# A change to a kernel

A Trainium2 kernel in raw Bass. Each change is traced through the code before it is run; then its result is given, and at the end why.

## The kernel

This version passes the check below. Parts that the changes do not touch are left out, as marked.

~~~python
from contextlib import ExitStack
import numpy as np
import concourse.bass as bass
from concourse import mybir
F32 = mybir.dt.float32
BF16 = mybir.dt.bfloat16
I32 = mybir.dt.int32
U32 = mybir.dt.uint32
ALU = mybir.AluOpType
ACT = mybir.ActivationFunctionType
AX = mybir.AxisListType
P = 128
HEADS = 16
HEAD_DIM = 16
PAIRS = HEAD_DIM // 2
# ... lines 16 to 18 left out
GROUP = 4
TERMS = [(0, 0), (0, 1), (0, 2), (1, 0), (1, 1), (2, 0)]
TROWS = len(TERMS) * HEAD_DIM
MROWS = 3
class Seq:
    def __init__(self, c, q=None):
        self.c, self.q = c, q
        self.index = c if q is None else 2 * q + c
        self.parity = c % 2
    def plus(self, n):
        return Seq(self.c + n, self.q)
class Signal:
    def __init__(self, sem, per, primed=0):
        self.sem, self.per, self.primed = sem, per, primed
    def due(self, s, n):
        return s.q is not None or s.c * self.per + n > 0
    def at(self, s, n):
        value = s.c * self.per + n + self.primed
        assert value > 0, "nothing to wait for, or prime it"
        return value if s.q is None else s.index * self.per + (n + self.primed)
def tower(nc, x, weight, w_qk, w_v, w_o, w_gate, w_exp, rope, ident, identb, mask, tables, out):
    B, S, _ = out.shape
    DEPTH, D = weight.shape
    C = D // P
    T = S // P
    E = w_gate.shape[2]
    G = HEADS // GROUP
# ... lines 46 to 49 left out
    RT = 8
# ... lines 51 to 59 left out
    N1, N2 = len(U1), len(U2)
# ... lines 61 to 65 left out
    YB = (2, 3)
    with ExitStack() as ctx:
        def sb(name, shape, dt=F32):
            return ctx.enter_context(nc.sbuf_tensor(name, shape, dt))
        def signal(name, per, primed=0):
            return Signal(ctx.enter_context(nc.semaphore(name)), per, primed)
        wqk = sb("wqk", [P, C, 4, P])
        wv = sb("wv", [P, C, D])
        wo = sb("wo", [P, C, D])
# ... lines 75 to 77 left out
        idf = sb("idf", [P, P])
# ... lines 79 to 81 left out
        before = sb("before", [P, 2, P], BF16)
# ... lines 83 to 91 left out
        xn = sb("xn", [P, T, D])
        xnT = sb("xnT", [P, C, S])
        turn = sb("turn", [P, 4, S])
        qk = sb("qk", [P, 2, 2, S])
        parts = sb("parts", [P, 3, 2, 2, S], BF16)
        qs = [sb(f"qs{p}", [TROWS + MROWS, HEADS, S], BF16) for p in range(2)]
        ks = [sb(f"ks{p}", [TROWS + MROWS, HEADS, S], BF16) for p in range(2)]
        VN = T * HEADS * 2 * HEAD_DIM
        vbuf = sb("vbuf", [P, max(2 * VN, RT * W)])
        vaug = [vbuf[:, p * VN:(p + 1) * VN].rearrange("p (i h d) -> p i h d", i=T, h=HEADS)
                for p in range(2)]
        negm = sb("negm", [P, 2, T, GROUP])
        mrest = sb("mrest", [P, 2, T, GROUP])
        mparts = sb("mparts", [P, 2, T, MROWS, GROUP], BF16)
# ... lines 106 to 115 stand in the diff
        xr = sb("xr", [P, T, W])
        xn2 = xr[:, :, 0:D]
# ... lines 118 to 123 left out
        tw = turn[0:1, :, 0:NT * E]
        tn = qk[0:1, 0, :, :].rearrange("p a s -> p (a s)")[:, 0:8 * NT].rearrange("p (a n) -> p a n", n=NT)
# ... lines 126 to 132 stand in the diff
        consts = signal("front_consts", 0)
        consts2 = signal("later_consts", 0)
# ... lines 135 to 144 left out
        xt_rdy = signal("xT_ready", C)
        qk_ps = signal("qk_in_psum", 4)
        v_ps = signal("v_in_psum", 2)
        v_rdy = signal("v_ready", 2)
        turned = signal("rope_products", 8)
        roped = signal("rope_sums", 4)
        high = signal("high_parts", 2)
        less = signal("rests", 2)
        middle = signal("middle_parts", 2)
        low = signal("low_parts", 2)
        stacked = signal("stacked", 16 * 4 * len(TERMS))
# ... lines 156 to 159 left out
        mt_ps = signal("maxT_in_psum", G)
        mt_rdy = signal("maxT_ready", G)
        m_in = [signal(f"max_rows_in{p}", 16 * G // 2) for p in range(2)]
        s2_ps = signal("scoresT_in_psum", A2)
        exped = signal("exp_done", A2)
# ... lines 165 to 174 stand in the diff
        xn2_rdy = signal("xn2_ready", T)
        x2_ps = signal("x2T_in_psum", C)
        x2_rdy = signal("x2T_ready", C)
        g_ps = signal("gates_in_psum", 1, 1)
# ... lines 179 to 181 left out
        r_step = signal("route_step", 6, 1)
# ... lines 183 to 191 left out
        y_ps = signal("y_in_psum", RT, 2)
        y_rdy = signal("y_ready", RT, 2)
        y_out = [signal(f"y{u}_scattered", 16) for u in range(RT)]
        waited = signal("waited", 0)
# ... lines 196 to 212 left out
            return probs[:, k % RING, 0:n * w].rearrange("p (h w) -> p h w", w=w)
        def value(sig, rd, n):
# ... lines 215 to 220 stand in the diff
        def tile_no(rd, u):
            return rd[0] * RT + u if rd[1] is None else rd[1] * RT + (rd[0] * RT + u)
        def later_tiles(engine, tile):
# ... lines 224 to 228 left out
        def misc(m):
            return MB + m % 2
        @block.sync
        def _(sp):
            sp.dma_start(ids_all[:, 0:B, :], x).then_inc(ids_in.sem, 16)
            for dst, src in ((idf, ident), (wqk, w_qk), (trig, rope), (wv, w_v)):
                sp.dma_start(dst[:], src).then_inc(consts.sem, 16)
            for dst, src in ((idb, identb), (causal, mask[0]), (rank, mask[1]),
                             (before, tables[0]), (cnt, tables[1]), (tok, tables[2]), (tab, tables[3]), (wg, w_gate)):
# ... lines 238 to 257 stand in the diff
                sp.wait_ge(rows_in.sem, rows_in.at(f, 16 * T))
                sp.dma_start(res[f.parity][:, :, :], emb[f.parity][:, :, :]).then_inc(res_in.sem, 16)
# ... lines 260 to 287 stand in the diff
                    sp.wait_ge(routed.sem, routed.at(b, 16 * T))
                    sp.sem_inc(xr_free.sem, 1)
            schedule(sp, start, body, lambda s: None)
            def load(rd, u):
                row = sp.value_load(tiles[0:1, 0, bass.ds(tile_no(rd, u), 1)], min_val=0, max_val=E * CAP)
                if rd != (0, None):
                    sp.wait_ge(y_out[u].sem, value(y_out[u], rd, 0))
                sp.dma_start(xin[:, u, :], routed_rows[bass.ds(row, P), :]).then_inc(tile_in[u].sem, 16)
            sp.wait_ge(ta_step.sem, N_TA)
# ... lines 297 to 302 stand in the diff
                    sp.dma_start(routed_rows[E * CAP:E * CAP + P, :], pad).then_inc(padded.sem, 16)
                if n == NA - 3:
                    sp.wait_ge(tb_step.sem, 2)
                    for e in range(E // 2):
                        pad_rows(sp, e)
                load((n // RT, None), n % RT)
            sp.wait_ge(routed.sem, B * routed.per)
            sp.wait_ge(padded.sem, 16 * (E + 1))
            sp.wait_ge(tb_step.sem, N_TB)
            later_tiles(sp, load)
            for u in range(RT):
                sp.wait_ge(y_out[u].sem, NT // RT * 16)
        @block.gpsimd
        def _(pool):
# ... lines 317 to 338 left out
            def rope_sum(f, t, eo):
                pool.wait_ge(turned.sem, turned.at(f, 4 * t + eo + 3))
                if t == 0:
                    if low.due(f, 0):
                        pool.wait_ge(low.sem, low.at(f, 0))
                nc.gpsimd.tensor_tensor(qk[:, t, eo, :], turn[:, 2 * eo, :], turn[:, 2 * eo + 1, :],
                                        ALU.add if eo else ALU.subtract).then_inc(roped.sem, 1)
# ... lines 346 to 361 left out
            def base_tile(k, i):
                pool.wait_ge(xn2_rdy.sem, xn2_rdy.at(k, i + 1))
                nc.gpsimd.tensor_tensor(xr[:, i, D:2 * D], h2[:, i, :], xn2[:, i, :],
                                        ALU.add).then_inc(base.sem, 1)
            def route(k, i):
                if i == 0:
                    pool.wait_ge(p_rdy.sem, p_rdy.at(k, 1))
                    pool.wait_ge(base.sem, base.at(k, T))
                    pool.sem_inc(waited.sem, 1)
                nc.gpsimd.indirect_dma_start(
                    out=routed_rows, in_=xr[:, i, :], in_offset=None,
                    out_offset=bass.IndirectOffsetOnAxis(ap=pos[:, 1, i:i + 1].bitcast(U32), axis=0),
                    bounds_check=E * CAP - 1, oob_is_err=False).then_inc(routed.sem, 16)
            def start(s):
                f, n = s.plus(1), s.plus(2)
                for m in (f, n):
# ... lines 378 to 386 stand in the diff
                    mask_unit(s, t // N2, t % N2)
                    if not last:
# ... lines 389 to 392 left out
                            gather(n, t - 1)
                        if t in (6, 7):
# ... lines 395 to 416 stand in the diff
                nc.gpsimd.indirect_dma_start(
                    out=out_rows, in_=y[:, u, :], in_offset=None,
                    out_offset=bass.IndirectOffsetOnAxis(ap=xin[:, u, 2 * D:2 * D + 1].bitcast(U32), axis=0),
                    bounds_check=B * S - 1, oob_is_err=False).then_inc(y_out[u].sem, 16)
# ... lines 421 to 434 left out
        def _(act):
            def copy(dst, src, done):
                nc.scalar.activation(dst, src, ACT.Copy).then_inc(done.sem, 1)
            def xT(n, c):
# ... lines 439 to 452 stand in the diff
                    act.wait_ge(stacked.sem, stacked.at(f, 0))
                copy(parts[:, 0, t, :, :], qk[:, t, :, :], high)
            def middle_part(f, t):
                act.wait_ge(less.sem, less.at(f, t + 1))
                copy(parts[:, 1, t, :, :], qk[:, t, :, :], middle)
            def max_row(s, g, bank):
                act.wait_ge(mt_ps.sem, mt_ps.at(s, g + 1))
                used = m_in[g % 2]
                if used.due(s, 16 * (g // 2)):
                    act.wait_ge(used.sem, used.at(s, 16 * (g // 2)))
                copy(mrow[:, g % 2, :], ps[0:MROWS * GROUP, bank, 0:S // 2].bitcast(BF16), mt_rdy)
            def exp_unit(s, g, k):
# ... lines 465 to 469 left out
                if pv_done.due(s, last_use):
                    act.wait_ge(pv_done.sem, pv_done.at(s, last_use))
                nc.scalar.activation(probs[:, n % RING, 0:w], ps[:, S2B + n % 2, 0:w], ACT.Exp,
# ... lines 473 to 492 stand in the diff
                xT(f, 1)
                act.wait_ge(s_init.sem, N_INIT)
                for t in range(2):
# ... lines 496 to 501 stand in the diff
                xT(n, 0)
                xT(n, 1)
            def body(s, first, last):
                f, n = s.plus(1), s.plus(2)
                for t in range(A2):
                    g, k = t // N2, t % N2
                    exp_unit(s, g, k)
                    if k == 3 and not (first and g == 0):
                        out_T(s if g else s.plus(-1), (g - 1) % G)
                    if k == 5 and g < G - 1:
                        max_row(s, g + 1, misc((2, 8, 13)[g]))
                    if not last:
                        if t == 8:
# ... lines 515 to 535 stand in the diff
                copy(xinT[:, u % 2, :, :].rearrange("p c n -> p (c n)"), ps[:, u % 2, 0:D], xi_rdy)
            def tiles_T(a, b):
                for n in range(a, b):
                    tile_T((n // RT, None), n % RT)
            def end(s):
# ... lines 541 to 551 stand in the diff
                act.wait_ge(tb_step.sem, 2)
                for x_ in range(E // 2):
                    pad_rows(act, E // 2 + x_)
                    tiles_T(13 + x_, 14 + x_)
# ... lines 556 to 559 left out
        def _(dve):
            for p in range(2):
                nc.vector.memset(vaug[p], 1.0).then_inc(s_init.sem, 1)
            for sig in (n_step[1], r_step, h2_rdy, y_rdy):
                dve.sem_inc(sig.sem, sig.primed)
# ... lines 565 to 612 left out
            def products(f, t, x_):
                dve.wait_ge(qk_ps.sem, qk_ps.at(f, 2 * t + x_ + 1))
                if roped.due(f, 2 * t):
                    dve.wait_ge(roped.sem, roped.at(f, 2 * t))
                for eo in range(2):
                    nc.vector.tensor_tensor(turn[:, 2 * eo + x_, :], ps[:, misc(4 * t + x_), :],
                                            trig[:, (eo + x_) % 2, :], ALU.mult).then_inc(turned.sem, 1)
# ... lines 620 to 627 left out
            def split_max(s, g):
                dve.wait_ge(s1_max.sem, s1_max.at(s, (g + 1) * N1))
# ... lines 630 to 634 left out
                nc.vector.tensor_tensor(r, m, q[:, :, 0, :], ALU.subtract).then_inc(m_step.sem, 1)
                dve.wait_ge(m_step.sem, m_step.at(s, 3 * g + 2))
# ... lines 637 to 657 stand in the diff
                dve.wait_ge(res_in.sem, res_in.at(k, 16))
# ... lines 659 to 665 stand in the diff
            def choose(s):
                k = s.plus(-1)
                dve.wait_ge(g_ps.sem, g_ps.at(k, 1))
                sc = ps[:, misc(18), 0:T * E].rearrange("p (i e) -> p i e", e=E)
# ... lines 670 to 683 left out
            def positions(s):
# ... lines 685 to 689 left out
                bank = misc(18)
# ... lines 691 to 697 left out
                nc.vector.tensor_tensor(slot[:, 1, :, :], slot[:, 0, :, :], onehot[:, :, :], ALU.mult)\
                    .then_inc(r_step.sem, 1)
                dve.wait_ge(r_step.sem, r_step.at(k, 5))
                nc.vector.tensor_reduce(pos[:, 0, :], slot[:, 1, :, :], AX.X, ALU.add).then_inc(r_step.sem, 1)
                dve.wait_ge(r_step.sem, r_step.at(k, 6))
# ... lines 703 to 706 left out
            def start(s):
                f, n = s.plus(1), s.plus(2)
                for piece in range(11):
                    front_norm(f, piece)
                dve.wait_ge(consts.sem, 16 * N_CONST)
# ... lines 712 to 717 stand in the diff
                                            ALU.subtract).then_inc(less.sem, 1)
                for t in range(2):
                    dve.wait_ge(middle.sem, middle.at(f, t + 1))
                    nc.vector.tensor_tensor(parts[:, 2, t, :, :], qk[:, t, :, :], parts[:, 1, t, :, :],
                                            ALU.subtract).then_inc(low.sem, 1)
                dve.wait_ge(consts2.sem, 16 * N_CONST2)
# ... lines 724 to 729 left out
            def body(s, first, last):
                f, b, n = s.plus(1), s.plus(-1), s.plus(2)
                for t in range(A1):
                    if not last or t + LEAD < A1:
                        maximum(*ahead(s, t))
                    if t % N1 == 3 and not (last and t // N1 == G - 1):
                        split_max(*ahead(s, t)[0:2])
# ... lines 737 to 761 stand in the diff
            starts = cut(0, E)
            fills = cut(E, 32)
# ... lines 764 to 835 left out
            def tile_sum(rd, u):
                dve.wait_ge(y_ps.sem, value(y_ps, rd, u + 1))
                nc.vector.tensor_tensor(y[:, u, :], ps[:, YB[u % 2], 0:D], xin[:, u, D:2 * D],
                                        ALU.add).then_inc(y_rdy.sem, 1)
            def tile_sums(a, b):
                for n in range(a, b):
                    tile_sum((n // RT, None), n % RT)
# ... lines 843 to 849 stand in the diff
                residual(e, 1)
                for piece in range(11):
                    back_norm(s, piece)
                    if piece in (1, 3, 5, 7, 8, 9):
# ... lines 854 to 862 left out
                tile_sums(14, NA)
            schedule(dve, start, body, end)
# ... lines 865 to 871 stand in the diff
                for i in range(T):
                    mm = pe.transpose(ps[:, bank, i * P:(i + 1) * P], src[:, i, c * P:(c + 1) * P], idf[:, :])
                mm.then_inc(done.sem, 1)
            def turn_xn(n, c):
                pe.wait_ge(xn_rdy.sem, xn_rdy.at(n, T))
                turn_rows(xn, misc(23 + 2 * c), c, xt_ps)
            def project_qk(f, n, c):
                mm = pe.matmul(ps[:, misc((0, 1, 4, 5)[n]), :], wqk[:, c, n, :], xnT[:, c, :],
                               start=(c == 0), stop=(c == C - 1))
                if c == C - 1:
                    mm.then_inc(qk_ps.sem, 1)
            def tokens_by(src, w, bank, tile, done):
                for c in range(C):
                    mm = pe.matmul(ps[:, bank, tile % 2 * D:(tile % 2 + 1) * D], src[:, c, tile * P:(tile + 1) * P],
                                   w[:, c, :], start=(c == 0), stop=(c == C - 1))
                if tile % 2:
                    mm.then_inc(done.sem, 1)
            def turn_max(s, g, bank):
                pe.wait_ge(m_rdy.sem, m_rdy.at(s, g + 1))
                view = ps[0:MROWS * GROUP, bank, 0:S // 2].bitcast(BF16)
                for i in range(T):
# ... lines 893 to 903 stand in the diff
                w = (i + 1) * P
                bank = S1B + at % 3
                if at == 0:
                    pe.wait_ge(stacked.sem, stacked.at(s, stacked.per))
# ... lines 908 to 911 left out
                for x_ in range(n):
# ... lines 913 to 915 left out
                    mm = pe.matmul(ps[:, bank, (x_ + 1) * w - P:(x_ + 1) * w], idb[:, :],
                                   causal[:, :], start=False, stop=True)
                mm.then_inc(s1_ps.sem, 1)
            def pass2_unit(s, g, k):
# ... lines 920 to 926 left out
                for x_ in range(n):
                    hd = g * GROUP + h0 + x_
                    mm = pe.matmul(ps[:, S2B + at % 2, x_ * w:(x_ + 1) * w],
# ... lines 930 to 932 left out
            def pv(s, g, j):
# ... lines 934 to 939 left out
                for k in units:
                    _, h0, nh = U2[k]
                    pr = p_unit(g * N2 + k, U2[k])
                    for x_ in range(nh):
                        hh = h0 + x_
                        mm = pe.matmul(ps[32 * hh:32 * hh + 32, PVB, j * P:S],
                                       vaug[s.parity][:, j, g * GROUP + hh, :], pr[:, x_, :],
                                       start=(j == 0), stop=(j == T - 1))
                    mm.then_inc(pv_done.sem, 1)
            def gates(s):
                k = s.plus(-1)
# ... lines 951 to 957 stand in the diff
                pe.wait_ge(g_step.sem, g_step.at(s.plus(-1), g_step.per))
                for i in range(T + 1):
                    for j in range(min(i + 1, T)):
                        mm = pe.matmul(ps[:, misc(18), (T + i) * E:(T + i + 1) * E],
                                       before[:, 0 if i == j else 1, :], onehot[:, j, :],
                                       start=(j == 0), stop=(j == min(i, T - 1)))
                mm.then_inc(r_ps.sem, 1)
# ... lines 965 to 967 left out
            def start(s):
# ... lines 969 to 972 left out
                pe.wait_ge(xt_rdy.sem, xt_rdy.at(f, C))
# ... lines 974 to 977 left out
                pe.wait_ge(turned.sem, turned.at(f, 2))
                for c in range(C):
                    project_qk(f, 2, c)
                pe.wait_ge(turned.sem, turned.at(f, 4))
                for c in range(C):
                    project_qk(f, 3, c)
                pe.wait_ge(turned.sem, turned.at(f, 6))
# ... lines 985 to 992 stand in the diff
                    pass1_unit(*ahead(s, t))
                    if t == A1 - 5:
                        pe.wait_ge(v_rdy.sem, v_rdy.at(f, 2))
                        turn_max(f, 0, misc(19))
                pe.wait_ge(mt_rdy.sem, mt_rdy.at(f, 1))
                turn_xn(n, 0)
                pe.wait_ge(xt_rdy.sem, xt_rdy.at(n, 1))
                turn_xn(n, 1)
            def body(s, first, last):
                f, b, n = s.plus(1), s.plus(-1), s.plus(2)
                for t in range(A2):
# ... lines 1004 to 1013 left out
                    if t == 0 and not last:
                        if first:
                            pe.wait_ge(v_rdy.sem, v_rdy.at(s, 1))
                        else:
                            pe.wait_ge(r_step.sem, r_step.at(b, 0))
                        pe.wait_ge(xt_rdy.sem, xt_rdy.at(f, 1))
                        project_qk(f, 0, 0)
                    if t == 1 and not last:
                        pe.wait_ge(xt_rdy.sem, xt_rdy.at(f, 2))
                        project_qk(f, 0, 1)
                    if t in (2, 4) and not last:
                        project_qk(f, 1, t // 4)
                    if t == 5:
                        if not last:
                            pe.wait_ge(turned.sem, turned.at(f, 2))
# ... lines 1029 to 1130 stand in the diff
                pe.wait_ge(tile_in[u].sem, value(tile_in[u], rd, 16))
                pe.wait_ge(xi_rdy.sem, value(xi_rdy, rd, u - 1))
                for c in range(C):
                    mm = pe.transpose(ps[:, u % 2, c * P:(c + 1) * P], xin[:, u, c * P:(c + 1) * P], idf[:, :])
                mm.then_inc(xi_ps.sem, 1)
            def expert_tile(rd, u):
# ... lines 1137 to 1139 left out
                for c in range(C):
                    mm = pe.matmul(ps[:, YB[u % 2], 0:D], xinT[:, u % 2, c, :],
                                   we[:, c, bass.ds(e, 1), :].rearrange("p a d -> p (a d)"),
                                   start=(c == 0), stop=(c == C - 1))
                mm.then_inc(y_ps.sem, 1)
# ... lines 1145 to 1148 left out
                    expert_tile((n // RT, None), n % RT)
            def end(s):
# ... lines 1151 to 1169 stand in the diff
                    turn_rows(xn2, misc(16 + c), c, x2_ps)
                expert_tiles(8, 9)
# ... lines 1172 to 1184 left out
def kernel(x, L0_tok_weight, L0_attn_W_qkv, L0_attn_W_o, L0_ffn_gate_w, L0_ffn_expert_w):
# ... lines 1186 to 1188 left out
    D = L0_tok_weight.shape[1]
    B, S = x.shape
    E = L0_ffn_gate_w.shape[0]
    C = D // P
# ... lines 1193 to 1207 left out
    before = np.stack([np.triu(np.ones((P, P)), 1), np.ones((P, P))], axis=1).astype(ml_dtypes.bfloat16)
# ... lines 1209 to 1230 left out
~~~

## The check

Each version is built for the chip and then run in the instruction-level simulator with its race detector on. The run must end, and the outputs must be finite and agree with the reference within bounds. A version can fail by a data race, a semaphore race, a deadlock, NaN or inf, wrong values, a read of memory that it has not written, or a refusal by the build. The simulator fills memory that was never written with NaN and refuses most reads of bytes that still belong to an earlier tile. The race detector takes semaphore waits and drains, with what follows from them, as order. Queue order serves between TensorE's matmuls and transposes, except in the row-tile case below; on another engine it does not order a compute instruction's write after an earlier compute instruction's read, whatever the distance. It also counts as data races, when nothing orders them, two engines on one PSUM bank and 32-partition quadrant, reads included; two matmuls from different row tiles of one tiling mode into one bank and quadrant; and two Pool instructions in which different Q7 cores both read or both write the same 16 partitions, the cores being counted from each operand's start partition. A wait on an engine's compute instruction covers its earlier compute instructions. Most reads of SBUF or PSUM bytes last written under another tensor's name are refused, padding included.

## Change 1, to the kernel above

~~~diff
--- before.py
+++ after.py
@@ -106,10 +106,9 @@
         mrow = sb("mrow", [MROWS * GROUP, 2, S], BF16)
         probs = sb("probs", [P, RING, 512])
         oT = sb("oT", [P, 2, S])
-        rden = sb("rden", [P, 2, T * GROUP])
-        attn = sb("attn", [P, T, D])
+        araw = sb("araw", [P, 2, S])
         res = [sb(f"res{p}", [P, T, D]) for p in range(2)]
-        bT = sb("bT", [P, C, S])
+        aT = sb("aT", [P, C, S])
         h2 = sb("h2", [P, T, D])
         gate = sb("gate", [P, 2, T, E])
         gmax = sb("gmax", [P, 2, T])
@@ -126,7 +125,7 @@
         pad = probs[:, 0:2, :].rearrange("p a s -> p (a s)")[:, 0:W]
         y = probs[:, 4:8, :].rearrange("p a (b d) -> p (a b) d", d=D)
         xin = vbuf[:, 0:RT * W].rearrange("p (u w) -> p u w", w=W)
-        xinT = xnT.rearrange("p c s -> p (c s)")[:, 0:2 * D].rearrange("p (u c n) -> p u c n", u=2, c=C)
+        xinT = xn.rearrange("p i d -> p (i d)")[:, 0:2 * D].rearrange("p (u c n) -> p u c n", u=2, c=C)
         ps = ctx.enter_context(nc.psum_tensor("ps", [P, 8, 512], F32))
         NORM_STEPS = 2 * T + 2 + 3 * 3
         ids_in = signal("ids_in", 0)
@@ -165,10 +164,8 @@
         masked = signal("probs_masked", A2)
         pv_done = signal("pv_done", A2)
         ot_rdy = signal("oT_ready", G)
-        o_ps = signal("o_in_psum", G)
-        rd_rdy = signal("denominators", G)
-        at_rdy = signal("attn_ready", G)
-        aT_ps = signal("attnT_in_psum", C, 1)
+        o_in = signal("outputs_moved", 16 * 2 * G)
+        rd_rdy = signal("denominators_inverted", C)
         aT_rdy = signal("attnT_ready", C)
         wo_ps = signal("proj_in_psum", 2)
         h2_rdy = signal("h2_ready", 2, 1)
@@ -215,6 +212,16 @@
             c, r = rd
             base_value = c * sig.per + n + sig.primed
             return base_value if r is None else r * sig.per + base_value
+        def stack(engine, f, part, t):
+            part_rdy = (high, middle, low)[part]
+            engine.wait_ge(part_rdy.sem, part_rdy.at(f, t + 1))
+            dst = (qs, ks)[t][f.parity]
+            for n, term in enumerate(TERMS):
+                if term[t] == part:
+                    for eo in range(2):
+                        r = n * HEAD_DIM + eo * PAIRS
+                        engine.dma_start(dst[r:r + PAIRS, :, :], parts[:, part, t, eo, :])\
+                            .then_inc(stacked.sem, 16)
         def pad_rows(engine, e):
             row = engine.value_load(cnt_i[0:1, e:e + 1], min_val=e * CAP, max_val=(e + 1) * CAP - P)
             engine.dma_start(routed_rows[bass.ds(row, P), :], pad).then_inc(padded.sem, 16)
@@ -238,20 +245,18 @@
                 sp.dma_start(dst[:], src).then_inc(consts2.sem, 16)
             for p in range(2):
                 sp.dma_start(ks[p][TROWS:TROWS + MROWS, :, :], tables[4]).then_inc(consts2.sem, 16)
-            def stack(f, part, t):
-                part_rdy = (high, middle, low)[part]
-                sp.wait_ge(part_rdy.sem, part_rdy.at(f, t + 1))
-                dst = (qs, ks)[t][f.parity]
-                for n, term in enumerate(TERMS):
-                    if term[t] == part:
-                        for eo in range(2):
-                            r = n * HEAD_DIM + eo * PAIRS
-                            sp.dma_start(dst[r:r + PAIRS, :, :], parts[:, part, t, eo, :])\
-                                .then_inc(stacked.sem, 16)
             def max_rows(s, g):
                 sp.wait_ge(mt_rdy.sem, mt_rdy.at(s, g + 1))
                 sp.dma_start(qs[s.parity][TROWS:TROWS + MROWS, g * GROUP:(g + 1) * GROUP, :],
                              mrow[:, g % 2, :]).then_inc(m_in[g % 2].sem, 16)
+            def move_out(s, g):
+                sp.wait_ge(ot_rdy.sem, ot_rdy.at(s, g + 1))
+                used = g // 2
+                if aT_rdy.due(s, used):
+                    sp.wait_ge(aT_rdy.sem, aT_rdy.at(s, used))
+                half = slice(g % 2 * (P // 2), (g % 2 + 1) * (P // 2))
+                for x_ in range(2):
+                    sp.dma_start(araw[half, x_, :], oT[x_:P:2, g % 2, :]).then_inc(o_in.sem, 16)
             def keep_residual(f, s):
                 if h2_rdy.due(s, 0):
                     sp.wait_ge(h2_rdy.sem, h2_rdy.at(s, 0))
@@ -260,28 +265,32 @@
             def start(s):
                 f = s.plus(1)
                 keep_residual(f, s)
+                sp.dma_start(wo[:], w_o).then_inc(consts2.sem, 16)
                 for part in range(3):
-                    stack(f, part, 0)
-                    stack(f, part, 1)
-                sp.dma_start(wo[:], w_o).then_inc(consts2.sem, 16)
+                    stack(sp, f, part, 0)
                 max_rows(f, 0)
                 sp.dma_start(we[:], w_exp).then_inc(experts_in.sem, 16)
             def body(s, first, last):
                 f, b = s.plus(1), s.plus(-1)
+                if not first:
+                    move_out(b, G - 1)
                 max_rows(s, 1)
                 if not last:
                     if s2_ps.due(s, 0):
                         sp.wait_ge(s2_ps.sem, s2_ps.at(s, 0))
-                    stack(f, 0, 0)
-                    stack(f, 1, 0)
+                    stack(sp, f, 0, 0)
+                    stack(sp, f, 1, 0)
+                move_out(s, 0)
                 max_rows(s, 2)
                 if not last:
-                    stack(f, 0, 1)
-                    stack(f, 2, 0)
-                    stack(f, 1, 1)
-                    stack(f, 2, 1)
+                    stack(sp, f, 0, 1)
+                    stack(sp, f, 2, 0)
+                    stack(sp, f, 1, 1)
+                    stack(sp, f, 2, 1)
                     keep_residual(f, s)
+                move_out(s, 1)
                 max_rows(s, 3)
+                move_out(s, 2)
                 if not last:
                     max_rows(f, 0)
                 if not first:
@@ -297,6 +306,7 @@
             sp.wait_ge(pv_done.sem, (B - 1) * pv_done.per)
             for n in range(NA):
                 if n == VN // W:
+                    move_out(Seq(B - 1), G - 1)
                     sp.wait_ge(pv_done.sem, B * pv_done.per)
                 if n == RT:
                     sp.wait_ge(tb_step.sem, 1)
@@ -378,9 +388,6 @@
                     gather_start(m)
                     for i in range(T):
                         gather(m, i)
-                for t in range(2):
-                    for eo in range(2):
-                        rope_sum(f, t, eo)
             def body(s, first, last):
                 f, b, n = s.plus(1), s.plus(-1), s.plus(2)
                 for t in range(A2):
@@ -395,22 +402,19 @@
                             rope_sum(f, 0, t - 6)
                         if t == 9:
                             rest(f, 0)
-                        if t in (13, 14):
-                            rope_sum(f, 1, t - 13)
-                        if t == 15:
+                        if t in (12, 13):
+                            rope_sum(f, 1, t - 12)
+                        if t == 14:
                             low_part(f, 0)
-                        if t == 17:
+                        if t == 16:
                             rest(f, 1)
-                        if t == 20:
+                        if t == 19:
                             low_part(f, 1)
                     if not first:
-                        if 33 <= t < 33 + T:
-                            base_tile(b, t - 33)
-                        if t in (41, 42):
-                            route(b, t - 41)
-                        if t == 43:
-                            route(b, 2)
-                            route(b, 3)
+                        if 30 <= t < 30 + T:
+                            base_tile(b, t - 30)
+                        if 37 <= t < 37 + T:
+                            route(b, t - 37)
             def scatter(rd, u):
                 pool.wait_ge(y_rdy.sem, value(y_rdy, rd, u + 1))
                 pool.sem_inc(waited.sem, 1)
@@ -439,14 +443,16 @@
                 act.wait_ge(xt_ps.sem, xt_ps.at(n, c + 1))
                 if v_ps.due(n, 0):
                     act.wait_ge(v_ps.sem, v_ps.at(n, 0))
+                if n.c > 1 and g_ps.due(n.plus(-3), 1):
+                    act.wait_ge(g_ps.sem, g_ps.at(n.plus(-3), 1))
                 copy(xnT[:, c, :], ps[:, misc(23 + 2 * c), :], xt_rdy)
             def v_half(s, k):
                 f = s.plus(1)
                 act.wait_ge(v_ps.sem, v_ps.at(f, k + 1))
                 if pv_done.due(s, 0):
                     act.wait_ge(pv_done.sem, pv_done.at(s, 0))
-                copy(vaug[f.parity][:, 2 * k:2 * k + 2, :, 0:HEAD_DIM],
-                     ps[:, misc(12 + 3 * k), :].rearrange("p (i h d) -> p i h d", i=2, d=HEAD_DIM), v_rdy)
+                copy(vaug[f.parity][:, 2 * k:2 * k + 2, :, :].rearrange("p i h (d a) -> p i h d a", a=2)[:, :, :, :, 0],
+                     ps[:, misc(12 - k), :].rearrange("p (i h d) -> p i h d", i=2, d=HEAD_DIM), v_rdy)
             def high_part(f, t):
                 act.wait_ge(roped.sem, roped.at(f, 2 * t + 2))
                 if stacked.due(f, 0):
@@ -473,20 +479,16 @@
                                      scale=HEAD_DIM ** -0.5).then_inc(exped.sem, 1)
             def out_T(s, g):
                 act.wait_ge(pv_done.sem, pv_done.at(s, (g + 1) * N2))
-                if o_ps.due(s, g - 1):
-                    act.wait_ge(o_ps.sem, o_ps.at(s, g - 1))
+                if o_in.due(s, 32 * (g - 1)):
+                    act.wait_ge(o_in.sem, o_in.at(s, 32 * (g - 1)))
                 copy(oT[:, g % 2, :], ps[:, PVB, :], ot_rdy)
-            def attn_T(s, c):
-                k = s.plus(-1)
-                act.wait_ge(aT_ps.sem, aT_ps.at(k, c + 1))
-                if g_ps.due(k, 0):
-                    act.wait_ge(g_ps.sem, g_ps.at(k, 0))
-                copy(bT[:, c, :], ps[:, misc(6 + c), :], aT_rdy)
             def x2_T(s, c):
                 k = s.plus(-1)
                 act.wait_ge(x2_ps.sem, x2_ps.at(k, c + 1))
-                act.wait_ge(wo_ps.sem, wo_ps.at(k, 2))
-                copy(bT[:, c, :], ps[:, misc(16 + c), :], x2_rdy)
+                act.wait_ge(v_ps.sem, v_ps.at(s, 2))
+                if s.c < B - 1:
+                    act.wait_ge(v_ps.sem, v_ps.at(s.plus(1), 2))
+                copy(xnT[:, c, :], ps[:, misc(16 + c), :], x2_rdy)
             def start(s):
                 f, n = s.plus(1), s.plus(2)
                 xT(f, 0)
@@ -496,6 +498,8 @@
                     high_part(f, t)
                 for t in range(2):
                     middle_part(f, t)
+                for part in range(3):
+                    stack(act, f, part, 1)
                 v_half(s, 0)
                 v_half(s, 1)
                 max_row(f, 0, misc(19))
@@ -515,21 +519,19 @@
                             high_part(f, 0)
                         if t == 11:
                             middle_part(f, 0)
-                        if t == 16:
+                        if t == 14:
                             high_part(f, 1)
-                        if t == 19:
+                        if t == 18:
                             middle_part(f, 1)
-                        if t in (26, 31):
-                            v_half(s, t // 31)
+                        if t in (23, 25):
+                            v_half(s, t // 25)
                         if t == 38:
                             max_row(f, 0, misc(19))
-                        if t in (42, 43):
-                            xT(n, t - 42)
+                        if t in (41, 42):
+                            xT(n, t - 41)
                     if not first:
-                        if t in (13, 15):
-                            attn_T(s, t // 15)
-                        if t in (34, 35):
-                            x2_T(s, t - 34)
+                        if t in (29, 31):
+                            x2_T(s, t // 31)
             def tile_T(rd, u):
                 act.wait_ge(xi_ps.sem, value(xi_ps, rd, u + 1))
                 act.wait_ge(y_ps.sem, value(y_ps, rd, u - 1))
@@ -541,11 +543,7 @@
                 e = s.plus(1)
                 act.sem_inc(xi_rdy.sem, xi_rdy.primed)
                 out_T(s, G - 1)
-                tiles_T(0, 1)
-                attn_T(e, 0)
-                attn_T(e, 1)
-                tiles_T(1, 3)
-                tiles_T(3, 9)
+                tiles_T(0, 9)
                 x2_T(e, 0)
                 x2_T(e, 1)
                 tiles_T(9, 13)
@@ -637,21 +635,14 @@
                 nc.vector.tensor_copy(q[:, :, 1, :], r).then_inc(m_step.sem, 1)
                 dve.wait_ge(m_step.sem, m_step.at(s, 3 * g + 3))
                 nc.vector.tensor_tensor(q[:, :, 2, :], r, q[:, :, 1, :], ALU.subtract).then_inc(m_rdy.sem, 1)
-            def divide(s, g, bank):
-                dve.wait_ge(o_ps.sem, o_ps.at(s, g + 1))
-                o = ps[:, bank, :].rearrange("p (n d) -> p n d", d=2 * HEAD_DIM)
-                r = rden[:, g % 2, :]
-                nc.vector.reciprocal(r, o[:, :, HEAD_DIM]).then_inc(rd_rdy.sem, 1)
-                dve.wait_ge(rd_rdy.sem, rd_rdy.at(s, g + 1))
-                if g == 0:
-                    if aT_ps.due(s, 0):
-                        dve.wait_ge(aT_ps.sem, aT_ps.at(s, 0))
-                w = GROUP * HEAD_DIM
-                nc.vector.tensor_tensor(
-                    attn[:, :, g * w:(g + 1) * w].rearrange("p i (h d) -> p i h d", d=HEAD_DIM),
-                    ps[:, bank, :].rearrange("p (i h d) -> p i h d", i=T, d=2 * HEAD_DIM)[:, :, :, 0:HEAD_DIM],
-                    r.rearrange("p (i h a) -> p i h a", i=T, a=1).to_broadcast([P, T, GROUP, HEAD_DIM]),
-                    ALU.mult).then_inc(at_rdy.sem, 1)
+            def divide(s, c):
+                dve.wait_ge(o_in.sem, o_in.at(s, 64 * (c + 1)))
+                if c == 0 and wo_ps.due(s, 0):
+                    dve.wait_ge(wo_ps.sem, wo_ps.at(s, 0))
+                nc.vector.reciprocal(araw[:, 1, :], araw[:, 1, :]).then_inc(rd_rdy.sem, 1)
+                dve.wait_ge(rd_rdy.sem, rd_rdy.at(s, c + 1))
+                nc.vector.tensor_tensor(aT[:, c, :], araw[:, 0, :], araw[:, 1, :], ALU.mult)\
+                    .then_inc(aT_rdy.sem, 1)
             def residual(s, half):
                 k = s.plus(-1)
                 dve.wait_ge(wo_ps.sem, wo_ps.at(k, half + 1))
@@ -659,7 +650,7 @@
                 if base.due(k, 0):
                     dve.wait_ge(base.sem, base.at(k, 0))
                 nc.vector.tensor_tensor(h2[:, 2 * half:2 * half + 2, :], res[k.parity][:, 2 * half:2 * half + 2, :],
-                                        ps[:, misc(10 + half), :].rearrange("p (i d) -> p i d", i=2),
+                                        ps[:, misc(6 + half), :].rearrange("p (i d) -> p i d", i=2),
                                         ALU.add).then_inc(h2_rdy.sem, 1)
             def over(v):
                 return v.unsqueeze(2).to_broadcast([P, T, E])
@@ -712,6 +703,10 @@
                 for t in range(2):
                     products(f, t, 0)
                     products(f, t, 1)
+                    for eo in range(2):
+                        dve.wait_ge(turned.sem, turned.at(f, 4 * t + eo + 3))
+                        nc.vector.tensor_tensor(qk[:, t, eo, :], turn[:, 2 * eo, :], turn[:, 2 * eo + 1, :],
+                                                ALU.add if eo else ALU.subtract).then_inc(roped.sem, 1)
                 for t in range(2):
                     dve.wait_ge(high.sem, high.at(f, t + 1))
                     nc.vector.tensor_tensor(qk[:, t, :, :], qk[:, t, :, :], parts[:, 0, t, :, :],
@@ -737,25 +732,25 @@
                     if not last:
                         if t in (1, 4):
                             products(f, 0, t // 4)
-                        if t in (9, 12):
-                            products(f, 1, t // 12)
-                        for piece in {16: (0,), 17: (1,), 18: (2, 3), 20: (4, 5), 22: (6, 7), 23: (8,),
-                                      33: (9,), 34: (10,)}.get(t, ()):
+                        if t in (8, 11):
+                            products(f, 1, t // 11)
+                        for piece in {10: (0,), 12: (1,), 13: (2, 3), 17: (4, 5), 18: (6, 7), 32: (8,), 33: (9,),
+                                      35: (10,)}.get(t, ()):
                             front_norm(n, piece)
                     if not first:
                         if t == 7:
-                            divide(b, G - 1, misc(3))
-                        if t in (20, 23):
-                            residual(s, t // 23)
-                        for piece in {21: (0,), 22: (1,), 24: (2, 3), 26: (4, 5), 27: (6, 7), 28: (8,), 30: (9,),
-                                      31: (10,)}.get(t, ()):
+                            divide(b, 1)
+                        if t in (14, 19):
+                            residual(s, t // 19)
+                        for piece in {15: (0,), 16: (1,), 20: (2,), 21: (3,), 22: (4, 5), 23: (6, 7), 24: (8,),
+                                      26: (9,), 27: (10,)}.get(t, ()):
                             back_norm(b, piece)
-                        if t == 37:
+                        if t == 34:
                             choose(s)
-                        if t == 39:
+                        if t == 36:
                             positions(s)
-                    if t in (18, 29, 40):
-                        divide(s, t // N1 - 1, misc((9, 14, 21)[t // N1 - 1]))
+                    if t == 29:
+                        divide(s, 0)
             k = [0]
             def cut(at, n):
                 return tab[:, at:at + n]
@@ -843,7 +838,7 @@
             def end(s):
                 e = s.plus(1)
                 first_tiles()
-                divide(s, G - 1, misc(3))
+                divide(s, 1)
                 make_pad()
                 tile_sums(0, 2)
                 residual(e, 0)
@@ -865,7 +860,7 @@
             later_tiles(dve, tile_sum)
         @block.tensor
         def _(pe):
-            for sig in (aT_ps, g_ps, y_ps):
+            for sig in (g_ps, y_ps):
                 pe.sem_inc(sig.sem, sig.primed)
             pe.wait_ge(consts.sem, 16 * N_CONST)
             def turn_rows(src, bank, c, done):
@@ -893,11 +888,6 @@
                     mm = pe.transpose(view[:, i * P:(i + 1) * P],
                                       mparts[:, g % 2, i, :, :].rearrange("p a h -> p (a h)"), idb[:, :])
                 mm.then_inc(mt_ps.sem, 1)
-            def turn_out(s, g, bank):
-                pe.wait_ge(ot_rdy.sem, ot_rdy.at(s, g + 1))
-                for i in range(T):
-                    mm = pe.transpose(ps[:, bank, i * P:(i + 1) * P], oT[:, g % 2, i * P:(i + 1) * P], idf[:, :])
-                mm.then_inc(o_ps.sem, 1)
             def pass1_unit(s, g, k):
                 i, h0, n = U1[k]
                 at = g * N1 + k
@@ -951,7 +941,7 @@
                 pe.wait_ge(x2_rdy.sem, x2_rdy.at(k, C))
                 for i in range(T):
                     for c in range(C):
-                        mm = pe.matmul(ps[:, misc(18), i * E:(i + 1) * E], bT[:, c, i * P:(i + 1) * P],
+                        mm = pe.matmul(ps[:, misc(18), i * E:(i + 1) * E], xnT[:, c, i * P:(i + 1) * P],
                                        wg[:, c, :], start=(c == 0), stop=(c == C - 1))
                 mm.then_inc(g_ps.sem, 1)
             def ranks(s):
@@ -985,8 +975,8 @@
                 tokens_by(xnT, wv, misc(12), 0, v_ps)
                 tokens_by(xnT, wv, misc(12), 1, v_ps)
                 pe.wait_ge(turned.sem, turned.at(f, 8))
-                tokens_by(xnT, wv, misc(15), 2, v_ps)
-                tokens_by(xnT, wv, misc(15), 3, v_ps)
+                tokens_by(xnT, wv, misc(11), 2, v_ps)
+                tokens_by(xnT, wv, misc(11), 3, v_ps)
                 pe.wait_ge(s_init.sem, N_INIT)
                 pe.wait_ge(consts2.sem, 16 * N_CONST2)
                 for t in range(A1 - LEAD, A1):
@@ -1029,102 +1019,70 @@
                         else:
                             pe.wait_ge(r_step.sem, r_step.at(b, 0))
                         turn_max(s, 1, misc(2))
-                    if t == 7 and not first:
-                        if not last:
-                            pe.wait_ge(turned.sem, turned.at(f, 4))
+                    if t in (7, 8) and not last:
+                        pe.wait_ge(mt_rdy.sem, mt_rdy.at(s, 2))
+                        project_qk(f, 2, t - 7)
+                    if t in (9, 11) and not last:
+                        pe.wait_ge(turned.sem, turned.at(f, 4))
+                        project_qk(f, 3, t // 11)
+                    if t in (13, 14) and not first:
+                        pe.wait_ge(aT_rdy.sem, aT_rdy.at(b, C))
+                        if last:
+                            pe.wait_ge(mt_rdy.sem, mt_rdy.at(s, 2))
                         else:
-                            pe.wait_ge(xt_rdy.sem, xt_rdy.at(f, 2))
-                        turn_out(b, G - 1, misc(3))
-                    if t in (8, 9) and not last:
-                        pe.wait_ge(mt_rdy.sem, mt_rdy.at(s, 2))
-                        project_qk(f, 2, t - 8)
-                    if t in (11, 12) and not last:
-                        if first:
-                            pe.wait_ge(turned.sem, turned.at(f, 4))
-                        else:
-                            pe.wait_ge(at_rdy.sem, at_rdy.at(b, G))
-                        project_qk(f, 3, t - 11)
-                    if t == 13 and not first:
-                        pe.wait_ge(at_rdy.sem, at_rdy.at(b, G))
-                        if not last:
                             pe.wait_ge(turned.sem, turned.at(f, 6))
-                        else:
-                            pe.wait_ge(mt_rdy.sem, mt_rdy.at(s, 2))
-                        turn_rows(attn, misc(6), 0, aT_ps)
-                    if t == 15 and not first:
-                        if not last:
-                            pe.wait_ge(turned.sem, turned.at(f, 8))
-                        turn_rows(attn, misc(7), 1, aT_ps)
+                        tokens_by(aT, wo, misc(6), t - 13, wo_ps)
                     if t == 16:
                         if first:
                             pe.wait_ge(turned.sem, turned.at(f, 6))
                         else:
-                            pe.wait_ge(aT_rdy.sem, aT_rdy.at(b, 1))
+                            pe.wait_ge(h2_rdy.sem, h2_rdy.at(b, 1))
                         turn_max(s, 2, misc(8))
-                    if t == 18:
+                    if t in (18, 19) and not first:
+                        if last:
+                            pe.wait_ge(xt_rdy.sem, xt_rdy.at(f, 2))
+                        else:
+                            pe.wait_ge(turned.sem, turned.at(f, 8))
+                        tokens_by(aT, wo, misc(7), t - 16, wo_ps)
+                    if t in (22, 23) and not last:
+                        pe.wait_ge(mt_rdy.sem, mt_rdy.at(s, 3))
+                        tokens_by(xnT, wv, misc(12), t - 22, v_ps)
+                    if t in (24, 25) and not last:
                         if first:
                             pe.wait_ge(turned.sem, turned.at(f, 8))
                         else:
-                            pe.wait_ge(aT_rdy.sem, aT_rdy.at(b, 2))
-                        turn_out(s, 0, misc(9))
-                    if t in (19, 20) and not first:
-                        pe.wait_ge(aT_rdy.sem, aT_rdy.at(b, C))
-                        pe.wait_ge(mt_rdy.sem, mt_rdy.at(s, 3))
-                        tokens_by(bT, wo, misc(10), t - 19, wo_ps)
-                    if t in (22, 23) and not first:
-                        pe.wait_ge(at_rdy.sem, at_rdy.at(s, 1))
-                        tokens_by(bT, wo, misc(11), t - 20, wo_ps)
-                    if t in (25, 26) and not last:
-                        if first:
+                            pe.wait_ge(h2_rdy.sem, h2_rdy.at(b, 2))
+                        tokens_by(xnT, wv, misc(11), t - 22, v_ps)
+                    if t == 27:
+                        if last:
+                            pe.wait_ge(h2_rdy.sem, h2_rdy.at(b, 2))
+                        else:
+                            pe.wait_ge(v_rdy.sem, v_rdy.at(f, 2))
+                        turn_max(s, 3, misc(13))
+                    if t == 29 and not first:
+                        pe.wait_ge(xn2_rdy.sem, xn2_rdy.at(b, T))
+                        if last:
                             pe.wait_ge(mt_rdy.sem, mt_rdy.at(s, 3))
                         else:
-                            pe.wait_ge(h2_rdy.sem, h2_rdy.at(b, 1))
-                        tokens_by(xnT, wv, misc(12), t - 25, v_ps)
-                    if t == 27:
-                        if first:
-                            pe.wait_ge(at_rdy.sem, at_rdy.at(s, 1))
-                        else:
-                            pe.wait_ge(h2_rdy.sem, h2_rdy.at(b, 2))
-                        turn_max(s, 3, misc(13))
-                    if t == 29:
-                        if last:
-                            pe.wait_ge(h2_rdy.sem, h2_rdy.at(b, 1))
-                        else:
                             pe.wait_ge(v_rdy.sem, v_rdy.at(f, 1))
-                        turn_out(s, 1, misc(14))
-                    if t in (30, 31) and not last:
+                        turn_rows(xn2, misc(16), 0, x2_ps)
+                    if t == 31 and not first:
                         pe.wait_ge(mt_rdy.sem, mt_rdy.at(s, 4))
-                        tokens_by(xnT, wv, misc(15), t - 28, v_ps)
-                    if t == 34 and not first:
-                        pe.wait_ge(xn2_rdy.sem, xn2_rdy.at(b, T))
-                        pe.wait_ge(at_rdy.sem, at_rdy.at(s, 2))
-                        turn_rows(xn2, misc(16), 0, x2_ps)
-                    if t == 35 and not first:
-                        if last:
-                            pe.wait_ge(mt_rdy.sem, mt_rdy.at(s, 4))
-                        else:
-                            pe.wait_ge(v_rdy.sem, v_rdy.at(f, 2))
                         turn_rows(xn2, misc(17), 1, x2_ps)
-                    if t == 37 and not first:
+                    if t == 33 and not first:
                         gates(s)
+                    if t == 36 and not first:
+                        ranks(s)
                     if t == 38 and not last:
                         if first:
-                            pe.wait_ge(v_rdy.sem, v_rdy.at(f, 2))
+                            pe.wait_ge(mt_rdy.sem, mt_rdy.at(s, 4))
                         else:
                             pe.wait_ge(x2_rdy.sem, x2_rdy.at(b, 2))
                         turn_max(f, 0, misc(19))
-                    if t == 39 and not first:
-                        ranks(s)
-                    if t == 40:
-                        if not last:
-                            pe.wait_ge(mt_rdy.sem, mt_rdy.at(f, 1))
-                        else:
-                            pe.wait_ge(x2_rdy.sem, x2_rdy.at(b, 2))
-                        turn_out(s, 2, misc(21))
+                    if t == 41 and not last:
+                        pe.wait_ge(mt_rdy.sem, mt_rdy.at(f, 1))
+                        turn_xn(n, 0)
                     if t == 42 and not last:
-                        pe.wait_ge(at_rdy.sem, at_rdy.at(s, 3))
-                        turn_xn(n, 0)
-                    if t == 43 and not last:
                         pe.wait_ge(xt_rdy.sem, xt_rdy.at(n, 1))
                         turn_xn(n, 1)
             def turn_tile(rd, u):
@@ -1151,19 +1109,14 @@
                 e = s.plus(1)
                 pv(s, G - 1, 2)
                 pv(s, G - 1, 3)
-                pe.wait_ge(at_rdy.sem, at_rdy.at(s, 3))
-                turn_out(s, G - 1, misc(3))
                 pe.wait_ge(ta_step.sem, N_TA)
                 pe.wait_ge(experts_in.sem, 16)
                 turn_tile((0, None), 0)
-                pe.wait_ge(at_rdy.sem, at_rdy.at(s, G))
-                pe.wait_ge(r_step.sem, r_step.at(s, 0))
-                turn_rows(attn, misc(6), 0, aT_ps)
-                turn_rows(attn, misc(7), 1, aT_ps)
                 expert_tiles(0, 2)
                 pe.wait_ge(aT_rdy.sem, aT_rdy.at(s, C))
+                pe.wait_ge(r_step.sem, r_step.at(s, 0))
                 for tile in range(T):
-                    tokens_by(bT, wo, misc(10 + tile // 2), tile, wo_ps)
+                    tokens_by(aT, wo, misc(6 + tile // 2), tile, wo_ps)
                 expert_tiles(2, 8)
                 pe.wait_ge(xn2_rdy.sem, xn2_rdy.at(s, T))
                 for c in range(C):
~~~

### Trace

1. Hunks, in order.
- Buffers: `rden`, `attn`, `bT` go; `araw` [128,2,S] and `aT` [128,C,S] come. `xinT` moves from `xnT` to `xn`.
- Signals: `o_ps`, `at_rdy`, `aT_ps` go; `o_in` (per 16*2*G) comes; `rd_rdy` has per C.
- `stack` takes an engine; ACT stacks the k side in `start`.
- SP: `move_out` sends even and odd partitions of `oT` into `araw`; `wo` loads earlier. `max_rows` is kept.
- Pool: start `rope_sum` moves to DVE; units shift earlier.
- ACT: `xT` gains a `g_ps` wait; `v_half` writes interleaved columns from `misc(12 - k)`; `out_T` waits on `o_in`; `attn_T` goes; `x2_T` writes `xnT` after `v_ps` waits; `end` is shortened.
- DVE: `divide(s, c)` works on `araw`/`aT`; `residual` reads `misc(6 + half)`; the piece timetable shifts.
- PE: `turn_out` and the turns of `attn` go; projections use `misc(6)`, `misc(7)`; values use 12 and 11; `gates` reads `xnT`; `end` is shortened.

2. Layout of the output. `vaug` is set to 1.0, and `v_half` writes index 0 of each (d, a=2) pair. So PSUM rows 32*hh+2d hold values and the odd rows hold the sum of the probabilities. `oT[x_:P:2]` takes 64 partitions through dim 0: x_=0 values, x_=1 denominators. Four heads of 16 fill `half`; g=0 gives partitions 0–63 and g=1 gives 64–127, which form chunk c=0. `divide` inverts `araw[:,1,:]`, waits for `rd_rdy`, and multiplies. All operands are SBUF and fp32, and the same-engine read has its wait. The result is channels by tokens, as `tokens_by(aT, wo, ...)` needs.

3. `araw` reuse. `move_out(s,2)` has used=1 and waits `aT_rdy.at(s,1)`, raised by the multiply of chunk 0. `move_out(s,0)` waits for `aT_rdy.at(s,0)`, every product of the sequence before. Those waits cover DVE's reads.

4. Can different DMAs meet `o_in` waits? With G=4 and per=128, `out_T(s,2)` waits for base+32, while moves 0 and 1 may be in flight together, and the Trainium skill warns that two DMAs on one semaphore can fill each other's count. What stands before it is `divide(s,0)` at DVE t=29, which waits for base+64, all that has been issued: move 2 is held by `aT_rdy.at(s,1)`. `out_T(s,2)` comes at ACT t=36 (k==3, g=3, N2=11) after `pv_done` 33. PE's later pass-1 units reuse three score banks behind DVE maxima that follow t=29 in DVE order. The exact wait lines of `pass1_unit` are left out, but the bank rotation `S1B + at % 3` demands them. On that path, base+32 is already known.

5. The other `out_T` waits. g=0 at t=14 asks for 96 of the previous sequence; `divide(b,1)` at t=7 waited for 128. g=1 at t=25 asks for the same 128 while only move 0 of s is newly in flight. g=3 at t=3 of the next body asks for 64, already taken by `divide(s,0)`. No early increment fills these along the same kind of path.

6. Does the new SP order lock up? `divide(s,0)` needs move 1, which sits behind `keep_residual(f, s)` and the stacks. Those need `h2_rdy` of the residuals at DVE t=14 and 19, and low parts from Pool t=19, all before t=29. `out_T(s,1)` is at ACT t=25. No cycle shows.

7. `xnT` sharing. In the body `x2_T(s)` writes `xnT` after `v_ps.at(s.plus(1), 2)`, so the last value projection of f has read it. `gates` reads it at t=33. `xT(n, c)` at t=41 waits `g_ps.at(n.plus(-3), 1)`, and n-3 = s-1 is exactly the sequence gated. For s=0 the due value is -1+1=0, so there is no wait and no gates ran. The reuse is covered.

8. The body values of `x2_T`. Signal `v_ps` has per 2. For s=1, `v_ps.at(s,2)` = 1*2+2 = 4: sequences 0 and 1, both projected. For the last body, s=B-1, it is (B-1)*2+2 = 2B, and the second wait is skipped by `s.c < B - 1`. PE produced sequence 0 in `start` (tiles 1 and 3 give two increments) and f = s+1 in each body that is not last, so the total over the kernel is 2B.

9. What do the calls in `end` ask? ACT has `e = s.plus(1)` and then `x2_T(e, 0)`. Which s is it? DVE's `end` calls `residual(e, 1)`, whose k is e-1, and `back_norm(s, piece)` for the same sequence; SP's tail now names it `Seq(B - 1)`. So s.c = B-1 and e.c = B. Inside, `act.wait_ge(v_ps.sem, v_ps.at(s, 2))` is evaluated with its parameter s = Seq(B): B*2+2 = 2B+2. The guard `s.c < B - 1` removes only the second wait; the first is unconditional.

10. Can `v_ps` reach 2B+2? Its printed incrementers are the `tokens_by(xnT, wv, ...)` calls in PE `start` and in the non-last bodies. PE's `end` passes `wo_ps` to `tokens_by`, and `v_ps` has no priming: it is declared `signal("v_in_psum", 2)`, and the printed list of primed signals on PE is `(g_ps, y_ps)`. The final count is 2B, two short. The removed wait in `x2_T` was `wo_ps.at(k, 2)`, with k=B-1, which would be met; the new one uses s in place of k.

11. Consequence. ACT stops after `tiles_T(0, 9)`. `x2_rdy` for the last sequence never rises, so PE's `gates(e)` waits for `x2_rdy.at(k, C)` for ever, and the routing of the last sequence never comes. SP then waits at `tb_step.sem, 2`. The run cannot end.

12. Remaining places. `xinT` in `xn`: the last `turn_xn` and the last sequence's front norm precede the tail, and `x2_T` now needs `xnT`, which explains the move. The value banks 12 and 11 match `misc(12 - k)`, and the residual banks 6 and 7 match the projection banks. Start `rope_sum` on DVE waits for `turned` at 4t+eo+3, matching the products issued before it; `roped` gets four increments per sequence.

13. Weighing. The `o_in` sharing is the riskiest ordering but rests behind `divide`. The wait for 2B+2 on a semaphore that ends at 2B is certain on every schedule. The forecast is a hang in the tail, on the Activation engine at the first `x2_T(e, 0)`.

Verdict before the run: it deadlocks (chance of passing: 4 in 100).

### Result

The version failed with a semaphore race.

~~~text
SemaphoreRace: Activation (I-3251) waits for semaphore $138 outputs_moved >= 928, which can be met by SP (I-349) (incremented it to 912), SP (I-350) (incremented it to 928) and also by SP (I-355) (incremented it to 944), SP (I-356) (incremented it to 960): on hardware the wait may pass after either.
~~~

## Trying a fix

Activation waits for 928 = 7*128 + 32, so this is `out_T` for sequence 7, g=2. It counts move 0 (912, 928), while move 1 (944, 960) shares `o_in` and is ordered after neither the wait nor move 0's completion. Step 4 leant on `divide(s, 0)` through later maxima; `if not last or t + LEAD < A1` stops those early in the last body, likely this one. The line that set it off is the single `o_in`. A repair can keep move g+1 out of the count for buffer g % 2, as `m_in` does; one signal per half does that for every `out_T`, g=0 included. Steps 9 to 11 hold too: `x2_T(e, ...)` asks `v_ps` for 2B+2 where 2B is final, so that wait needs a guard.

~~~diff
--- before.py
+++ after.py
@@ -165,5 +165,5 @@
         pv_done = signal("pv_done", A2)
         ot_rdy = signal("oT_ready", G)
-        o_in = signal("outputs_moved", 16 * 2 * G)
+        o_in = [signal(f"outputs_moved{p}", 16 * G) for p in range(2)]
         rd_rdy = signal("denominators_inverted", C)
         aT_rdy = signal("attnT_ready", C)
@@ -257,5 +257,5 @@
                 half = slice(g % 2 * (P // 2), (g % 2 + 1) * (P // 2))
                 for x_ in range(2):
-                    sp.dma_start(araw[half, x_, :], oT[x_:P:2, g % 2, :]).then_inc(o_in.sem, 16)
+                    sp.dma_start(araw[half, x_, :], oT[x_:P:2, g % 2, :]).then_inc(o_in[g % 2].sem, 16)
             def keep_residual(f, s):
                 if h2_rdy.due(s, 0):
@@ -480,11 +480,13 @@
             def out_T(s, g):
                 act.wait_ge(pv_done.sem, pv_done.at(s, (g + 1) * N2))
-                if o_in.due(s, 32 * (g - 1)):
-                    act.wait_ge(o_in.sem, o_in.at(s, 32 * (g - 1)))
+                moved = o_in[g % 2]
+                if moved.due(s, 32 * (g // 2)):
+                    act.wait_ge(moved.sem, moved.at(s, 32 * (g // 2)))
                 copy(oT[:, g % 2, :], ps[:, PVB, :], ot_rdy)
             def x2_T(s, c):
                 k = s.plus(-1)
                 act.wait_ge(x2_ps.sem, x2_ps.at(k, c + 1))
-                act.wait_ge(v_ps.sem, v_ps.at(s, 2))
+                if s.c < B:
+                    act.wait_ge(v_ps.sem, v_ps.at(s, 2))
                 if s.c < B - 1:
                     act.wait_ge(v_ps.sem, v_ps.at(s.plus(1), 2))
@@ -637,5 +639,6 @@
                 nc.vector.tensor_tensor(q[:, :, 2, :], r, q[:, :, 1, :], ALU.subtract).then_inc(m_rdy.sem, 1)
             def divide(s, c):
-                dve.wait_ge(o_in.sem, o_in.at(s, 64 * (c + 1)))
+                for moved in o_in:
+                    dve.wait_ge(moved.sem, moved.at(s, 32 * (c + 1)))
                 if c == 0 and wo_ps.due(s, 0):
                     dve.wait_ge(wo_ps.sem, wo_ps.at(s, 0))
~~~

Each half now gains 32 per move and 64 per sequence. The next move on a half follows both its `out_T` copy, through `ot_rdy`, and the `divide` that counted the last one, through `aT_rdy`, so no early increment remains. In the tail the `x2_ps` wait already covers PE's value projections and gates. One semaphore is added after three were dropped. The main risk is another race or bank conflict in the shifted timetable, behind left-out lines. Chance of passing: 77 in 100.

The patched version passed the check.

The run confirms that the two counters and the guard pass together; neither hunk was run alone, and nothing was run on a chip. The patch cures the race: the next move on each half comes after the wait and the counted increments. Keeping one `v_ps` wait for s.c < B gives up nothing of the change. That the wait for 928 falls in the last body is the cause's reading, since the value of B is left out.

## Why change 1 failed

The DMA page of the Trainium skill says that a DMA's completion increments arrive as its engines finish, so two DMAs in flight on one semaphore can fill each other's count. An increment that a wait does not count is safe when it is ordered after the wait or after the counted increments. Before the change `out_T` waited on `o_ps`, raised by TensorE transposes one step at a time, and no DMA counted there.

The second fault's rule is that a count may not be asked beyond what its producers raise: `x2_T` must not ask `v_ps` for a sequence that has no projection.

A chip could be harmed by the race: the wait may pass before move 0 has read `oT[:, 0, :]`, which Activation then overwrites. How often was not run.

The trace in hindsight. Step 4 found the exact wait and closed it wrongly: "PE's later pass-1 units reuse three score banks behind DVE maxima that follow t=29". `LEAD` is not printed, but `not (last and t // N1 == G - 1)` on `split_max` shows that the last quarter works for the next sequence, and t=3, 14, 25 finishing groups 1, 2, 3 gives a lead of about 18 of 44. In the last body the maxima then likely stop near t=26, before `divide(s, 0)` at 29. The next printed DVE link, `ranks` at t=36, likely comes too late for `out_T` there.

Step 13 repeats step 4's error with "rests behind `divide`". Step 5 leaves out the call `out_T(s, G - 1)` in `end`, but its conclusion is not shown false. Moves 0 and 2 wait for `aT_rdy`, so they are issued only after a `divide` has seen every earlier increment, which covers the waits of g=1 and g=3, the one in `end` included. The wait of g=0 likely rests on maxima between t=7 and t=14, which the last body still has.

The hang of steps 9 to 11 holds on the printed arithmetic but was never reported by a run, since the race came first. The patched version skips that wait in `end`, and its run ended.

To carry over. When several DMAs count on one semaphore and a wait asks for an earlier one, check what orders the later DMA's increments after the wait or after the increments that it counts, or what shows the waiting engine beforehand that the count is reached. A chain through other engines has to be retraced in the last body, where `last` removes its links.
